# A change to a kernel

A Trainium2 kernel in raw Bass. Each change is traced through the code before it is run; then its result is given, and at the end why.

## The inputs

From the reference program:

~~~python
kernel_name = 'mk_gnn_resnorm_d4_gnn_r64_590b6a'
~~~

The reference program's inputs, by name, type and shape:

~~~text
x: float32 [50000, 256]
src: int32 [25000]
dst: int32 [25000]
edge_type_16: int32 [25000]
edge_type_24: int32 [25000]
edge_weight: float32 [25000]
L0_gnn_W: float32 [256, 512]
L0_gnn_gamma: float32 [256]
L0_gnn_beta: float32 [256]
L1_gnn_W1: float32 [16, 64, 4, 4]
L1_gnn_root1: float32 [256, 256]
L1_gnn_bias1: float32 [256]
L1_gnn_W2: float32 [16, 64, 4, 4]
L1_gnn_root2: float32 [256, 256]
L1_gnn_bias2: float32 [256]
L2_gnn_relation_emb: float32 [24, 256]
L2_gnn_fc_w: float32 [256, 512]
L2_gnn_fc_b: float32 [256]
L3_gnn_W1: float32 [256, 256]
L3_gnn_b1: float32 [256]
L3_gnn_W2: float32 [256, 256]
L3_gnn_b2: float32 [256]
~~~

## The kernel

This version passes the check below. Parts that the changes do not touch are left out, as marked.

~~~python
from contextlib import ExitStack
import numpy as np
import concourse.bass as bass
from concourse import mybir
F32 = mybir.dt.float32
BF16 = mybir.dt.bfloat16
F16 = mybir.dt.float16
I32 = mybir.dt.int32
ALU = mybir.AluOpType
ACT = mybir.ActivationFunctionType
AX = mybir.AxisListType
P = 128
N_NODES, D, N_EDGES = 50000, 256, 25000
TILES = -(-N_NODES // P)
ROWS = TILES * P
RING = 8
# ... lines 17 to 21 left out
ITEMS = ITEM_CHUNKS * P
R1, R2 = 16, 24
GROUP = 32
K3 = 3 * GROUP
# ... lines 26 to 28 left out
OTHER, NODE, KIND, WEIGHT = range(4)
LOAD, STORE, LAST = range(3)
class Graph:
    def __init__(self, sb, name):
        self.meta = sb(f"{name}_meta", [P, ITEMS, 4], F32)
        self.keep = sb(f"{name}_keep", [P, ITEMS], F32)
        self.share = sb(f"{name}_share", [P, ITEMS], F32)
        self.table = sb(f"{name}_table", [1, 3, ITEMS], I32)
        self.groups = sb(f"{name}_groups", [1, 1], I32)
# ... lines 38 to 40 left out
def at(group, offset):
    return group * RING + offset, offset % RING, group + offset // RING
class Phase:
# ... lines 44 to 54 left out
    def sb(self, name, shape, dt):
        return self.ctx.enter_context(self.nc.sbuf_tensor(f"{self.name}_{name}", shape, dt))
    def ps(self, name, shape, dt=F32):
        return self.ctx.enter_context(self.nc.psum_tensor(f"{self.name}_ps_{name}", shape, dt))
# ... lines 59 to 66 left out
def load_groups(eng, graph):
    return eng.value_load(graph.groups[0:1, 0:1], min_val=1, max_val=-(-MAX_ITEMS // RING))
def move_tiles(sp, graph, s, tiles, source, result, target, residual=None, lead=0):
# ... lines 70 to 76 left out
        sp.dma_start(tiles[:, slot, :], source[bass.ds(row, P), :]).then_inc(s["in_x"][slot], 16)
# ... lines 78 to 84 left out
    rows = rows_of(load_regs, LOAD, 0)
    for k in range(RING):
        load(rows[k], k)
    groups = load_groups(sp, graph)
    rows = rows_of(load_regs, LOAD, RING)
    for k in range(lead):
        load(rows[k], k, k + 1)
    with sp.Fori(0, groups) as g:
        rows, next_rows = rows_of(store_regs, STORE, g * RING), rows_of(load_regs, LOAD, (g + 1) * RING + lead)
        for k in range(RING):
            item = g * RING + k
            if lead:
                load(next_rows[k], (k + lead) % RING, item + (lead + 1))
            sp.wait_ge(s["out_ready"], item + 1)
            sp.dma_start(target[bass.ds(rows[k], P), :], result[:, k, :]).then_inc(s["stored"][k], 16)
            if not lead:
                load(next_rows[k], k, item + 1)
    for slot in range(RING):
        sp.wait_ge(s["stored"][slot], (groups + 1) * 16)
        sp.sem_inc(s["passed"], 1)
# ... lines 105 to 111 stand in the diff
        pool.memset(gathered[:, slot, :], 0.0).then_inc(s["g_zeroed"], 1)
    pool.wait_ge(s["g_zeroed"], RING)
    if gathered.shape[2] > D:
        for slot in range(RING):
            pool.memset(gathered[:, slot, D:], 1.0).then_inc(s["g_zeroed"], 1)
        pool.wait_ge(s["g_zeroed"], 2 * RING)
    def gather(item, slot):
        pool.tensor_copy(index[:, slot, :], graph.meta[:, bass.ds(item, 1), OTHER].bitcast(I32))\
            .then_inc(s["index_copied"], 1)
        pool.wait_ge(s["index_copied"], item + 1)
        pool.sem_inc(s["passed"], 1)
        pool.indirect_dma_start(gathered[:, slot, 0:D], None, source[0:N_NODES, :],
                                bass.IndirectOffsetOnAxis(ap=index[:, slot, :], axis=0),
                                bounds_check=limit, oob_is_err=False).then_inc(s["in_g"][slot], 16)
# ... lines 126 to 134 stand in the diff
    for slot in range(extra):
        pool.wait_ge(s[s["g_last"]], groups * RING + slot + 1)
        pool.sem_inc(s["passed"], 1)
        gather((groups + 1) * RING + slot, slot)
    for slot in range(RING):
        pool.wait_ge(s["in_g"][slot], (groups + 1 + (slot < extra)) * 16)
        pool.sem_inc(s["passed"], 1)
def ring_sems(ph, x_done, g_done="g_done", residual=False):
    s = {k: ph.sem(k) for k in ("zeroed", "out_ready", "passed", "g_zeroed", "index_copied")}
    s["in_x"] = [ph.sem(f"in_x{k}") for k in range(RING)]
    s["in_g"] = [ph.pool_dma_sem(f"in_g{k}") for k in range(RING)]
    s["stored"] = [ph.sem(f"stored{k}") for k in range(RING)]
    if residual:
        s["in_res"] = [ph.sem(f"in_res{k}") for k in range(RING)]
        s["res_done"] = ph.sem("res_done")
    s["name"], s["x_done"], s["g_last"] = ph.name, x_done, g_done
# ... lines 151 to 154 left out
    def step(self, instruction):
        self.count += 1
        instruction.then_inc(self.sem, 1)
        self.eng.wait_ge(self.sem, self.count)
# ... lines 159 to 162 left out
        self.iota_kind = sb("iota_kind", [P, K3], F32)
# ... lines 164 to 171 left out
        self.ident = sb("ident", [P, P], F32)
        self.ident_b = sb("ident_b", [P, P], BF16)
        self.before = sb("before", [P, P], BF16)
        self.not_before = sb("not_before", [P, P], BF16)
def make_constants(nc, c):
    with Phase(nc, "const") as ph:
        made, numbered, spared = ph.sem("made"), ph.sem("numbered"), ph.sem("spared")
# ... lines 179 to 228 left out
        s_hot, s_hist, s_start = ph.sem("hot"), ph.sem("hist"), ph.sem("start")
# ... lines 230 to 264 left out
                def make(column, k, sem):
                    for o in range(2):
                        a = dve.snap(column + o * (EC + 1)) if not isinstance(column, int) else column + o * (EC + 1)
                        dve.tensor_scalar(onehot[0:EP, o, k, :], c.iota16[0:EP, :], flat(bucket)[:, bass.ds(a, 1)], None,
                                          ALU.is_equal).then_inc(sem, 1)
# ... lines 270 to 436 left out
def pass_wait(eng, s, sem, value):
    eng.wait_ge(sem, value)
    eng.sem_inc(s["passed"], 1)
def one_hot(dve, c, graph, out, item, weight, sem):
    dve.tensor_scalar(out, c.iota[:, 0:P], graph.meta[:, bass.ds(item, 1), NODE],
                      weight, ALU.is_equal, ALU.mult).then_inc(sem, 1)
class Pair:
    def __init__(self, group, n):
        self.number = group * PAIRS + n
        self.item = group * RING + 2 * n
        self.slot = 2 * n % RING
        self.lap = group + n // PAIRS
        self.both = slice(self.slot, self.slot + 2)
    def each(self):
        return [(self.item + q, self.slot + q) for q in range(2)]
    def wait(self, eng, sem):
        eng.wait_ge(sem, self.number + 1)
    def wait_items(self, eng, sem):
        eng.wait_ge(sem, self.item + 2)
def run_pairs(eng, graph, steps):
    groups = load_groups(eng, graph)
    for n in range(-max(ahead for _, ahead in steps), 0):
        for step, ahead in steps:
# ... lines 460 to 467 left out
        self.sum, self.minus_mean, self.squares, self.sd, self.scale, self.bias = (
            ph.sb(f"{name}_{k}", [P, RING], F32) for k in ("sum", "minus_mean", "squares", "sd", "scale", "bias"))
        self.junk = ph.sb(f"{name}_junk", [P, 2, D], F32)
        self.centred, self.squared, self.rooted, self.scaled, self.shifted = (
            ph.sem(f"{name}_{k}") for k in ("centred", "squared", "rooted", "scaled", "shifted"))
        self.eps = eps
    def centre(self, dve, pair):
        dve.tensor_scalar(self.minus_mean[:, pair.both], self.sum[:, pair.both], -1.0 / D, None, ALU.mult)\
            .then_inc(self.centred, 1)
# ... lines 477 to 484 left out
    def invert(self, dve, pair):
        pair.wait(dve, self.rooted)
        dve.reciprocal(self.scale[:, pair.both], self.sd[:, pair.both]).then_inc(self.scaled, 1)
    def shift(self, dve, pair):
        pair.wait(dve, self.scaled)
        dve.tensor_tensor(self.bias[:, pair.both], self.minus_mean[:, pair.both], self.scale[:, pair.both], ALU.mult)\
            .then_inc(self.shifted, 1)
    def apply(self, act, s, pair, result, values):
        pass_wait(act, s, self.shifted, pair.number + 1)
        for _, k in pair.each():
            act.wait_ge(s["stored"][k], (pair.lap + 1) * 16)
            act.activation(result[:, k, :], values[:, k, :], ACT.Identity, scale=self.scale[:, k:k + 1],
                           bias=self.bias[:, k:k + 1]).then_inc(s["out_ready"], 1)
def mean_layer(nc, c, graph, w, gamma, beta, eps, x_in, x_out):
    with Phase(nc, "l0") as ph:
        x, gathered, agg_t, x_t, products, scaled, shifted, summed, result = (
            ph.sb(k, [P, RING, D], F32) for k in ("x", "gathered", "agg_t", "x_t", "products", "scaled", "shifted",
                                                  "summed", "result"))
        index = ph.sb("index", [P, RING, 1], I32)
        hot = ph.sb("hot", [P, RING, P], F32)
        ps_a = [ph.ps(f"a{k}", [P, 2 * D])[:, 0:D] for k in range(2)]
        ps_x = [ph.ps(f"x{k}", [P, 2 * D])[:, 0:D] for k in range(2)]
        ps_b = [ph.ps(f"b{k}", [P, 2 * D])[:, 0:D] for k in range(4)]
        s = ring_sems(ph, "summed", "a_done")
# ... lines 509 to 520 left out
                def make(pair):
                    for j, k in pair.each():
                        one_hot(dve, c, graph, hot[:, k, :], j, graph.meta[:, bass.ds(j, 1), WEIGHT], s["made"])
# ... lines 524 to 554 left out
                dve.sem_inc(s["acc"], 1)
# ... lines 556 to 561 left out
                def evacuate(pair):
                    for j, k in pair.each():
                        act.wait_ge(s["turned"], j + 1)
                        act.copy(x_t[:, k, :], ps_x[k % 2]).then_inc(s["xt"], 1)
# ... lines 566 to 583 left out
                def turn(pair):
                    for j, k in pair.each():
                        pe.wait_ge(s["in_x"][k], (pair.lap + 1) * 16)
                        for f in range(2):
                            last = pe.transpose(ps_x[k % 2][:, f * P:(f + 1) * P], x[:, k, f * P:(f + 1) * P], c.ident[:])
                        last.then_inc(s["turned"], 1)
# ... lines 590 to 605 left out
        self.st, self.ag, self.dev, self.inv = (ph.sem(f"{name}_{k}") for k in ("st", "ag", "dev", "inv"))
    def moments(self, dve, s, values, j, p):
        dve.bn_stats(self.stats[:, p, :], values).then_inc(self.st, 1)
        pass_wait(dve, s, self.st, j + 1)
        dve.bn_aggr(self.mv[:, p, :], self.stats[:, p, :]).then_inc(self.ag, 1)
    def deviation(self, act, eps, j, p):
        act.wait_ge(self.ag, j + 1)
        act.activation(self.sd[:, p:p + 1], self.mv[:, p, 1:2], ACT.Sqrt, bias=eps[:]).then_inc(self.dev, 1)
    def inverse(self, dve, j, p):
        dve.wait_ge(self.dev, j + 1)
        dve.reciprocal(self.rs[:, p:p + 1], self.sd[:, p:p + 1]).then_inc(self.inv, 1)
    def apply(self, dve, out, values, p):
        return dve.tensor_scalar(out, values, self.mv[:, p, 0:1], self.rs[:, p:p + 1], ALU.subtract, ALU.mult)
def count_edges(nc, c, graph, node_rows):
    HALF = RING // 2
    with Phase(nc, "count") as ph:
        hot = ph.sb("hot", [P, RING, P], BF16)
        kind = ph.sb("kind", [P, RING, R1], BF16)
        window = ph.sb("window", [P, R1, ITEMS], F32)
        total = ph.sb("total", [P, R1, ITEMS], F32)
# ... lines 626 to 633 left out
        s = {k: ph.sem(k) for k in ("made", "counted", "taken", "zeroed", "passed", "turned", "named", "named_out",
                                    "summed", "hot_t", "kind2", "looked", "own", "shared", "chain", "last")}
        row_in = [ph.sem(f"row{h}") for h in range(2)]
        with nc.Block() as block:
# ... lines 638 to 654 left out
                    sp.sem_inc(s["passed"], 1)
# ... lines 656 to 660 left out
                def make(item, half):
                    for q in range(HALF):
                        dve.tensor_scalar(hot[:, half * HALF + q, :], c.iota16[:, 0:P],
                                          graph.meta[:, bass.ds(item + q, 1), NODE], None, ALU.is_equal)
                    kinds(kind[:, half * HALF:(half + 1) * HALF, :], item, HALF).then_inc(s["made"], 1)
# ... lines 666 to 675 left out
                dve.sem_inc(s["passed"], 1)
# ... lines 677 to 682 left out
                    dve.sem_inc(s["passed"], 1)
# ... lines 684 to 718 left out
            def _(pe):
# ... lines 720 to 724 left out
                with pe.Fori(0, groups) as g:
                    for half in range(2):
                        pe.wait_ge(s["made"], g * 2 + half + 1)
                        pe.wait_ge(s["taken"], g * 2 + half + 1)
                        for q in range(HALF):
                            k = half * HALF + q
                            last = pe.matmul(ps_c[half][:, q * R1:(q + 1) * R1], hot[:, k, :], kind[:, k, :],
                                             start=True, stop=True)
                        last.then_inc(s["counted"], 1)
                regs = [pe.alloc_register(f"last{k}") for k in range(RING)]
                pe.wait_ge(s["summed"], 1)
                with pe.Fori(0, (groups + 1) // 2) as pair:
                    for h in range(2):
                        g = pair * 2 + h
                        pe.load(regs, graph.table[0:1, LAST, bass.ds(g * RING, RING)])
                        pass_wait(pe, s, s["hot_t"], g + 1)
                        for k in range(RING):
                            item = pe.snap(regs[k], min_val=0, max_val=ITEMS - 1)
                            last = pe.matmul(ps_e[h][:, k * R1:(k + 1) * R1], hot_t[:, h, k, :],
                                             total[:, :, bass.ds(item, 1)].rearrange("p r k -> p (r k)"), start=True, stop=True)
# ... lines 745 to 1043 stand in the diff
LN_SCALE = 16
class InverseRoot:
    def __init__(self, ph, name):
        self.v = ph.sb(f"{name}_v", [P, 2], F32)
        self.log = ph.sb(f"{name}_log", [P, 2], F32)
        self.y = ph.sb(f"{name}_y", [P, 2], F32)
        self.a = ph.sb(f"{name}_a", [P, 2], F32)
        self.b = ph.sb(f"{name}_b", [P, 2], F32)
        self.root = ph.sb(f"{name}_root", [P, 2], F32)
        self.have_v, self.logged, self.first, self.s_a, self.s_b, self.done = (
            ph.sem(f"{name}_{k}") for k in ("have_v", "logged", "first", "s_a", "s_b", "done"))
    def guess(self, act, shift, j, p):
        act.wait_ge(self.have_v, j + 1)
        act.activation(self.log[:, p:p + 1], self.v[:, p:p + 1], ACT.Ln, scale=float(2 ** LN_SCALE)).then_inc(self.logged, 1)
        act.wait_ge(self.logged, j + 1)
        act.activation(self.y[:, p:p + 1], self.log[:, p:p + 1], ACT.Exp, scale=-0.5, bias=shift[:])\
            .then_inc(self.first, 1)
    def refine(self, dve, j, p):
        y, q = self.y[:, p:p + 1], slice(p, p + 1)
        dve.wait_ge(self.first, j + 1)
# ... lines 1064 to 1068 left out
def attention_hop(nc, c, graph, name, head_w, tail_w, shift, x_in, x_out, residual=None):
    last_hop = residual is not None
    with Phase(nc, name) as ph:
        x = ph.sb("x", [P, RING, D], F32)
        res = ph.sb("res", [P, RING, D], F32) if last_hop else None
        gathered = ph.sb("gathered", [P, RING, D + 1], F32)
        index = ph.sb("index", [P, RING, 1], I32)
        kind = ph.sb("kind", [P, RING, GROUP], F32)
        mask = ph.sb("mask", [P, RING, P], BF16)
        kind_t = ph.sb("kind_t", [GROUP, 2, P], F32)
        x_t = ph.sb("x_t", [P, 2, D], F32)
# ... lines 1080 to 1088 left out
        sums = ph.sb("sums", [P, 4], F32)
# ... lines 1090 to 1094 left out
        squares = ph.sb("squares", [P, D], F32)
        total_sq = ph.sb("total_sq", [P, 2], F32)
        summed = ph.sb("summed", [P, 2, D], F32) if last_hop else None
        result = ph.sb("result", [P, RING, D], F32)
        restart = ph.sb("restart", [P, ITEMS], F32)
        ps_x = ph.ps("x", [P, 2 * D])
        ps_k = ph.ps("k", [P, 2 * D])
        ps_h = ph.ps("h", [P, 2 * D])
        ps_w = ph.ps("w", [P, 2 * D])
# ... lines 1104 to 1111 left out
        inv = InverseRoot(ph, "inv")
        if last_hop:
            s["summed"] = ph.sem("summed")
# ... lines 1115 to 1124 left out
                def make(j, k, lap):
                    dve.tensor_scalar(kind[:, k, :], c.iota[:, 0:GROUP], graph.meta[:, bass.ds(j, 1), KIND], None,
                                      ALU.is_equal)
                    dve.tensor_scalar(mask[:, k, :], c.iota[:, 0:P], graph.meta[:, bass.ds(j, 1), NODE], MASK,
                                      ALU.not_equal, ALU.mult).then_inc(s["made"], 1)
# ... lines 1130 to 1236 left out
                def evacuate(j, k, lap):
                    act.wait_ge(s["turned"], j + 1)
                    act.copy(x_t[:, k % 2, :], ps_x[:, 0:D]).then_inc(s["xt"], 1)
                    act.copy(kind_t[:, k % 2, :], ps_k[0:GROUP, 0:P]).then_inc(s["kt"], 1)
# ... lines 1241 to 1246 left out
                def measure(j, k, lap):
                    act.wait_ge(s["y"], j + 1)
                    act.activation(squares[:], y[:, k % 2, :], ACT.Square, accum_out=total_sq[:, k % 2:k % 2 + 1])\
                        .then_inc(s["squared"], 1)
                    inv.guess(act, shift, j, k % 2)
# ... lines 1252 to 1293 left out
                def transpose(j, k, lap):
                    pe.wait_ge(s["expo"], j + 1)
                    pe.transpose(ps_t[:, 0:P], expo[:, k % 4, 0:P], c.ident[:]).then_inc(s["t_done"], 1)
# ... lines 1297 to 1316 left out
        self.root = [sb(f"root{k}", [P, 2, D], F32) for k in range(2)]
        self.table = [sb(f"blocks{k}", [K3, 4 * D], BF16) for k in range(2)]
        self.bias = [sb(f"l1_bias{k}", [P, D], F32) for k in range(2)]
# ... lines 1320 to 1323 left out
        self.eps = sb("eps", [P, 1], F32)
        self.shift = sb("shift", [P, 1], F32)
# ... lines 1326 to 1401 left out
        def sb(name, shape, dt):
            return ctx.enter_context(nc.sbuf_tensor(name, shape, dt))
# ... lines 1404 to 1448 left out
~~~

## The check

Each version is built for the chip and then run in the instruction-level simulator with its race detector on. The run must end, and the outputs must be finite and agree with the reference within bounds. A version can fail by a data race, a semaphore race, a deadlock, NaN or inf, wrong values, a read of memory that it has not written, or a refusal by the build. The simulator fills memory that was never written with NaN and refuses most reads of bytes that still belong to an earlier tile.

## Change 1, to the kernel above

~~~diff
--- before.py
+++ after.py
@@ -105,7 +105,7 @@
         for sem in (s["in_x"][slot],) if residual is None else (s["in_x"][slot], s["in_res"][slot]):
             sp.wait_ge(sem, (groups + 1 + (slot < lead)) * 16)
             sp.sem_inc(s["passed"], 1)
-def gather_rows(pool, graph, s, index, gathered, source, extra=0):
+def gather_rows(pool, graph, s, index, gathered, source, extra=0, more=None):
     limit = pool.alloc_register(f"limit_{s['name']}")
     pool.reg_mov(limit, N_NODES - 1)
     for slot in range(RING):
@@ -126,9 +126,15 @@
     for k in range(RING):
         gather(k, k)
     groups = load_groups(pool, graph)
+    if more:
+        step, ahead = more
+        for n in range(ahead):
+            step(Pair(0, n))
     with pool.Fori(0, groups) as g:
         for k in range(RING):
             item, slot, _ = at(g, k)
+            if more and k % 2 == 0:
+                step(Pair(g, k // 2 + ahead))
             pool.wait_ge(s[s["g_last"]], item + 1)
             pool.sem_inc(s["passed"], 1)
             gather(item + RING, slot)
@@ -745,299 +751,262 @@
                         last.then_inc(s["looked"], 1)
 def relation_layer(nc, c, graph, name, root, table, bias, eps, x_in, x_out, residual=None):
     with Phase(nc, name) as ph:
-        x = ph.sb("x", [P, RING, D], F32)
-        res = None if residual is None else ph.sb("res", [P, RING, D], F32)
-        gathered = ph.sb("gathered", [P, RING, D], F32)
+        x, gathered, x_t, total, biased, result = (
+            ph.sb(k, [P, RING, D], F32) for k in ("x", "gathered", "x_t", "total", "biased", "result"))
+        res, summed = (None, None) if residual is None else (ph.sb(k, [P, RING, D], F32) for k in ("res", "summed"))
         index = ph.sb("index", [P, RING, 1], I32)
-        hot = ph.sb("hot", [P, 2, P], F32)
+        hot = ph.sb("hot", [P, RING, P], F32)
         kind = ph.sb("kind", [P, RING, K3], BF16)
         first = ph.sb("first", [P, RING], F32)
-        kind_t = ph.sb("kind_t", [K3, 2, P], BF16)
-        x_t = ph.sb("x_t", [P, 2, D], F32)
-        part = ph.sb("part", [P, 4, D], F32)
-        message = ph.sb("message", [P, 2, 2, D], F32)
-        total = ph.sb("total", [P, 2, D], F32)
-        biased = ph.sb("biased", [P, 4, D], F32)
-        summed = ph.sb("summed", [P, 2, D], F32)
-        result = ph.sb("result", [P, RING, D], F32)
-        ps_x = [ph.ps(f"x{k}", [P, 2 * D])[:, 0:D] for k in range(2)]
+        kind_t = ph.sb("kind_t", [K3, RING, P], BF16)
+        part = ph.sb("part", [P, 2, 4, D], F32)
+        message = ph.sb("message", [P, 4, 2, D], F32)
+        ps_x = ph.ps("x", [P, 2, D])
         ps_k = ph.ps("k", [P, 4 * D], BF16)
-        ps_w = ph.ps("w", [P, 4 * D])
-        ps_b = [ph.ps(f"b{k}", [P, 2 * D])[:, 0:D] for k in range(2)]
-        s = ring_sems(ph, "a_done", "multiplied", residual is not None)
-        for k in ("made_kind", "made_hot", "a_done", "xt", "kt", "w_done", "multiplied", "message", "b_done", "total",
-                  "biased"):
+        ps_w = [ph.ps(f"w{k}", [P, 4 * D]) for k in range(2)]
+        ps_b = [ph.ps(f"b{k}", [P, 2, D]) for k in range(2)]
+        s = ring_sems(ph, "turned", "multiplied", residual is not None)
+        for k in ("made_kind", "made_hot", "turned", "xt", "kt", "w_done", "multiplied", "message", "b_done", "total",
+                  "biased", "summed"):
             s[k] = ph.sem(k)
-        norm = OldNorm(ph, s, "norm") if residual is not None else None
+        norm = Norm(ph, "norm", eps) if residual is not None else None
         with nc.Block() as block:
             @block.sync
             def _(sp):
-                move_tiles(sp, graph, s, x, x_in, result, x_out, None if residual is None else (res, residual))
+                move_tiles(sp, graph, s, x, x_in, result, x_out, None if residual is None else (res, residual), lead=4)
             @block.gpsimd
             def _(pool):
-                gather_rows(pool, graph, s, index, gathered, x_in)
+                def add_bias(pair):
+                    for j, k in pair.each():
+                        if residual is None:
+                            pool.wait_ge(s["total"], j + 2)
+                            pool.sem_inc(s["passed"], 1)
+                            pool.tensor_tensor(biased[:, k, :], total[:, k, :], bias[:], ALU.add).then_inc(s["biased"], 1)
+                        else:
+                            pool.wait_ge(s["in_res"][k], (pair.lap + 1) * 16)
+                            pool.sem_inc(s["passed"], 1)
+                            pool.tensor_tensor(biased[:, k, :], res[:, k, :], bias[:], ALU.add).then_inc(s["res_done"], 1)
+                gather_rows(pool, graph, s, index, gathered, x_in, more=(add_bias, 0 if residual is None else 3))
             @block.vector
             def _(dve):
-                def make_kind(j, k, lap):
-                    dve.tensor_scalar(first[:, k:k + 1], graph.keep[:, bass.ds(j, 1)], -1.0, 1.0, ALU.mult, ALU.add)
-                    dve.tensor_scalar(kind[:, k, :], c.iota_kind[:], graph.meta[:, bass.ds(j, 1), KIND], None,
-                                      ALU.is_equal).then_inc(s["made_kind"], 1)
-                def make_hot(j, k, lap):
-                    one_hot(dve, c, graph, hot[:, k % 2, :], j, graph.share[:, bass.ds(j, 1)], s["made_hot"])
-                def multiply(j, k, lap):
-                    dve.wait_ge(s["in_g"][k], (lap + 1) * 16)
-                    dve.wait_ge(s["w_done"], j + 1)
-                    rows = gathered[:, k, :].rearrange("p (b i) -> p i b", i=4).unsqueeze(3).broadcast_to([P, 4, 64, 4])
-                    dve.tensor_tensor(part[:].rearrange("p i (b o) -> p i b o", o=4), rows,
-                                      ps_w[:].rearrange("p (i b o) -> p i b o", i=4, o=4), ALU.mult)\
-                        .then_inc(s["multiplied"], 1)
-                    dve.wait_ge(s["multiplied"], j + 1)
-                    dve.tensor_tensor(message[:, k % 2, :, :], part[:, 0:2, :], part[:, 2:4, :], ALU.add)\
-                        .then_inc(s["message"], 1)
-                def finish(j, k, lap):
-                    p = k % 2
-                    dve.wait_ge(s["b_done"], j + 1)
-                    dve.scalar_tensor_tensor(total[:, p, :], total[:, 1 - p, :], graph.keep[:, bass.ds(j, 1)],
-                                             ps_b[p], ALU.mult, ALU.add).then_inc(s["total"], 1)
-                    make_hot(*at_plus(j, k, lap, 2))
-                    dve.wait_ge(s["total"], j + 1)
-                    dve.tensor_tensor(biased[:, k % 4, :], total[:, p, :], bias[:], ALU.add).then_inc(s["biased"], 1)
-                    if residual is not None:
-                        dve.wait_ge(s["in_res"][k], (lap + 1) * 16)
-                        dve.wait_ge(s["biased"], j + 1)
-                        dve.tensor_tensor(summed[:, p, :], biased[:, k % 4, :], res[:, k, :], ALU.add)\
-                            .then_inc(s["res_done"], 1)
-                        dve.wait_ge(s["res_done"], j + 1)
-                        norm.moments(dve, s, summed[:, p, :], j, p)
-                def normalise(j, k, lap):
-                    norm.inverse(dve, j, k % 2)
-                    dve.wait_ge(s["stored"][k], (lap + 1) * 16)
-                    dve.wait_ge(norm.inv, j + 1)
-                    norm.apply(dve, result[:, k, :], summed[:, k % 2, :], k % 2).then_inc(s["out_ready"], 1)
+                def make_kind(pair):
+                    dve.tensor_scalar(first[:, pair.both], graph.keep[:, bass.ds(pair.item, 2)], -1.0, 1.0, ALU.mult, ALU.add)
+                    for j, k in pair.each():
+                        dve.tensor_scalar(kind[:, k, :], c.iota_kind[:], graph.meta[:, bass.ds(j, 1), KIND], None,
+                                          ALU.is_equal).then_inc(s["made_kind"], 1)
+                def make_hot(pair):
+                    for j, k in pair.each():
+                        one_hot(dve, c, graph, hot[:, k, :], j, graph.share[:, bass.ds(j, 1)], s["made_hot"])
+                def multiply(pair):
+                    if not isinstance(pair.number, int) or pair.number > 0:
+                        pass_wait(dve, s, s["message"], pair.item)
+                    for j, k in pair.each():
+                        dve.wait_ge(s["in_g"][k], (pair.lap + 1) * 16)
+                        dve.wait_ge(s["w_done"], j + 1)
+                        rows = gathered[:, k, :].rearrange("p (b i) -> p i b", i=4).unsqueeze(3).broadcast_to([P, 4, 64, 4])
+                        dve.tensor_tensor(part[:, k % 2].rearrange("p i (b o) -> p i b o", o=4), rows,
+                                          ps_w[k % 2][:].rearrange("p (i b o) -> p i b o", i=4, o=4), ALU.mult)\
+                            .then_inc(s["multiplied"], 1)
+                def add_parts(pair):
+                    for j, k in pair.each():
+                        dve.wait_ge(s["multiplied"], j + 1)
+                        dve.tensor_tensor(message[:, k % 4], part[:, k % 2, 0:2, :], part[:, k % 2, 2:4, :], ALU.add)\
+                            .then_inc(s["message"], 1)
+                def add_up(pair):
+                    pass_wait(dve, s, s["b_done"], pair.number + 1)
+                    for j, k in pair.each():
+                        dve.wait_ge(s["total"], j + 1)
+                        dve.scalar_tensor_tensor(total[:, k, :], total[:, (k - 1) % RING, :],
+                                                 graph.keep[:, bass.ds(j, 1)], ps_b[k // 2 % 2][:, k % 2, :],
+                                                 ALU.mult, ALU.add).then_inc(s["total"], 1)
+                def add_residual(pair):
+                    pass_wait(dve, s, s["res_done"], pair.item + 2)
+                    for j, k in pair.each():
+                        dve.wait_ge(s["total"], j + 2)
+                        dve.scalar_tensor_tensor(summed[:, k, :], total[:, k, :], 1.0, biased[:, k, :], ALU.mult, ALU.add,
+                                                 accum_out=norm.sum[:, k:k + 1]).then_inc(s["summed"], 1)
+                def centre(pair):
+                    pair.wait_items(dve, s["summed"])
+                    norm.centre(dve, pair)
                 dve.memset(total[:], 0.0).then_inc(s["zeroed"], 1)
                 dve.memset(result[:], 0.0).then_inc(s["zeroed"], 1)
                 dve.wait_ge(s["zeroed"], 2)
-                groups = load_groups(dve, graph)
-                for k in range(RING):
-                    make_kind(*at(0, k))
-                make_hot(*at(0, 0))
-                make_hot(*at(0, 1))
-                multiply(*at(0, 0))
-                multiply(*at(0, 1))
-                finish(*at(0, 0))
-                with dve.Fori(0, groups) as g:
-                    for k in range(RING):
-                        multiply(*at(g, k + 2))
-                        finish(*at(g, k + 1))
-                        if residual is not None:
-                            normalise(*at(g, k))
-                        make_kind(*at(g + 1, k))
+                dve.sem_inc(s["total"], 1)
+                if residual is None:
+                    run_pairs(dve, graph, ((add_up, 1), (multiply, 3), (make_hot, 3), (add_parts, 3), (make_kind, 6)))
+                else:
+                    run_pairs(dve, graph, ((add_up, 1), (multiply, 3), (add_residual, 1), (make_hot, 3), (add_parts, 3),
+                                           (lambda p: norm.invert(dve, p), 0), (make_kind, 6),
+                                           (lambda p: norm.shift(dve, p), 0), (centre, 1)))
             @block.scalar
             def _(act):
-                def evacuate(j, k, lap):
-                    act.wait_ge(s["a_done"], j + 1)
-                    act.copy(kind_t[:, k % 2, :], ps_k[0:K3, 0:P]).then_inc(s["kt"], 1)
-                    act.activation(x_t[:, k % 2, :], ps_x[k % 2], ACT.Copy, scale=first[:, k:k + 1])\
-                        .then_inc(s["xt"], 1)
-                groups = load_groups(act, graph)
-                evacuate(*at(0, 0))
-                evacuate(*at(0, 1))
-                evacuate(*at(0, 2))
-                if residual is not None:
-                    norm.deviation(act, eps, 0, 0)
-                with act.Fori(0, groups) as g:
-                    for k in range(RING):
-                        j = g * RING + k
-                        evacuate(*at(g, k + 3))
-                        if residual is not None:
-                            norm.deviation(act, eps, j + 1, (k + 1) % 2)
-                        else:
-                            act.wait_ge(s["stored"][k], (g + 1) * 16)
-                            act.wait_ge(s["biased"], j + 1)
-                            act.activation(result[:, k, :], biased[:, k % 4, :], ACT.Relu).then_inc(s["out_ready"], 1)
+                def evacuate(pair):
+                    pair.wait(act, s["turned"])
+                    act.copy(kind_t[:, pair.both, :], ps_k[0:K3, 0:2 * P].rearrange("p (k n) -> p k n", n=P))\
+                        .then_inc(s["kt"], 1)
+                    for j, k in pair.each():
+                        act.activation(x_t[:, k, :], ps_x[:, k % 2, :], ACT.Copy, scale=first[:, k:k + 1])\
+                            .then_inc(s["xt"], 1)
+                def relu(pair):
+                    for j, k in pair.each():
+                        act.wait_ge(s["stored"][k], (pair.lap + 1) * 16)
+                        act.wait_ge(s["biased"], j + 1)
+                        act.activation(result[:, k, :], biased[:, k, :], ACT.Relu).then_inc(s["out_ready"], 1)
+                if residual is None:
+                    run_pairs(act, graph, ((evacuate, 5), (relu, 0)))
+                else:
+                    run_pairs(act, graph, ((lambda p: norm.spread(act, p, summed), 0), (evacuate, 5),
+                                           (lambda p: norm.apply(act, s, p, result, summed), 0)))
             @block.tensor
             def _(pe):
-                def turn(j, k, lap):
-                    pe.wait_ge(s["made_kind"], j + 1)
-                    pe.transpose(ps_k[0:K3, 0:P], kind[:, k, :], c.ident_b[:])
-                    pe.wait_ge(s["in_x"][k], (lap + 1) * 16)
-                    for f in range(2):
-                        last = pe.transpose(ps_x[k % 2][:, f * P:(f + 1) * P], x[:, k, f * P:(f + 1) * P], c.ident[:])
-                    last.then_inc(s["a_done"], 1)
-                def blocks(j, k, lap):
-                    pe.wait_ge(s["kt"], j + 1)
-                    if not isinstance(j, int) or j > 0:
-                        pe.wait_ge(s["multiplied"], j)
-                    for h in range(2):
-                        last = pe.matmul(ps_w[:, h * 2 * D:(h + 1) * 2 * D], kind_t[:, k % 2, :],
-                                         table[:, h * 2 * D:(h + 1) * 2 * D], start=True, stop=True)
-                    last.then_inc(s["w_done"], 1)
-                def products(j, k, lap):
-                    pe.wait_ge(s["made_hot"], j + 1)
-                    pe.wait_ge(s["xt"], j + 1)
-                    for f in range(2):
-                        pe.matmul(ps_b[k % 2], x_t[:, k % 2, f * P:(f + 1) * P], root[:, f, :], start=(f == 0), stop=False)
-                    pe.wait_ge(s["message"], j + 1)
-                    for i in range(2):
-                        last = pe.matmul(ps_b[k % 2], hot[:, k % 2, :], message[:, k % 2, i, :], start=False, stop=(i == 1))
+                def turn(pair):
+                    if not isinstance(pair.number, int) or pair.number > 0:
+                        pe.wait_ge(s["xt"], pair.item)
+                    for j, k in pair.each():
+                        pe.wait_ge(s["made_kind"], j + 1)
+                        pe.transpose(ps_k[0:K3, k % 2 * P:(k % 2 + 1) * P], kind[:, k, :], c.ident_b[:])
+                        pe.wait_ge(s["in_x"][k], (pair.lap + 1) * 16)
+                        for f in range(2):
+                            last = pe.transpose(ps_x[:, k % 2, f * P:(f + 1) * P], x[:, k, f * P:(f + 1) * P], c.ident[:])
+                    last.then_inc(s["turned"], 1)
+                def blocks(pair):
+                    pair.wait(pe, s["kt"])
+                    for j, k in pair.each():
+                        if not isinstance(pair.number, int) or pair.number > 0:
+                            pe.wait_ge(s["multiplied"], j - 1)
+                        for h in range(2):
+                            last = pe.matmul(ps_w[k % 2][:, h * 2 * D:(h + 1) * 2 * D], kind_t[:, k, :],
+                                             table[:, h * 2 * D:(h + 1) * 2 * D], start=True, stop=True)
+                        last.then_inc(s["w_done"], 1)
+                def products(pair):
+                    pair.wait_items(pe, s["made_hot"])
+                    pair.wait_items(pe, s["message"])
+                    for j, k in pair.each():
+                        sums = ps_b[k // 2 % 2][:, k % 2, :]
+                        for f in range(2):
+                            pe.matmul(sums, x_t[:, k, f * P:(f + 1) * P], root[:, f, :], start=(f == 0), stop=False)
+                        for i in range(2):
+                            last = pe.matmul(sums, hot[:, k, :], message[:, k % 4, i, :], start=False, stop=(i == 1))
                     last.then_inc(s["b_done"], 1)
-                groups = load_groups(pe, graph)
-                turn(*at(0, 0))
-                blocks(*at(0, 0))
-                turn(*at(0, 1))
-                products(*at(0, 0))
-                blocks(*at(0, 1))
-                turn(*at(0, 2))
-                with pe.Fori(0, groups) as g:
-                    for k in range(RING):
-                        products(*at(g, k + 1))
-                        blocks(*at(g, k + 2))
-                        turn(*at(g, k + 3))
-def at_plus(j, k, lap, more):
-    return j + more, (k + more) % RING, lap + (k + more) // RING
+                run_pairs(pe, graph, ((products, 2), (turn, 5), (blocks, 4)))
 def interaction_layer(nc, c, graph, w1, w2, bias, eps, x_in, x_out):
     with Phase(nc, "l3") as ph:
-        x = ph.sb("x", [P, RING, D], F32)
-        gathered = ph.sb("gathered", [P, RING, D], F32)
+        x, gathered, agg_t, x_t, mix_t, biased, leaky, summed, result = (
+            ph.sb(k, [P, RING, D], F32) for k in ("x", "gathered", "agg_t", "x_t", "mix_t", "biased", "leaky", "summed",
+                                                  "result"))
         index = ph.sb("index", [P, RING, 1], I32)
-        hot = ph.sb("hot", [P, 2, P], F32)
-        agg_t = ph.sb("agg_t", [P, 2, D], F32)
-        mix_t = ph.sb("mix_t", [P, 2, D], F32)
-        x_t = ph.sb("x_t", [P, 2, D], F32)
-        biased = ph.sb("biased", [P, 2, D], F32)
-        leaky = ph.sb("leaky", [P, 2, D], F32)
-        squares = ph.sb("squares", [P, D], F32)
-        length = ph.sb("length", [P, 3, 2], F32)
-        summed = ph.sb("summed", [P, 2, D], F32)
-        result = ph.sb("result", [P, RING, D], F32)
+        hot = ph.sb("hot", [P, RING, P], F32)
+        squares = ph.sb("squares", [P, 2, D], F32)
+        square_sum, length, guarded, inverse = (ph.sb(k, [P, RING], F32) for k in ("square_sum", "length", "guarded",
+                                                                                   "inverse"))
         ps_a = [ph.ps(f"a{k}", [P, 2 * D])[:, 0:D] for k in range(2)]
         ps_x = [ph.ps(f"x{k}", [P, 2 * D])[:, 0:D] for k in range(2)]
-        ps_b = [ph.ps(f"b{k}", [P, 2 * D])[:, 0:D] for k in range(2)]
-        s = ring_sems(ph, "summed")
-        for k in ("made", "a_done", "g_done", "acc", "xt", "mix", "b_done", "biased", "leaky", "squared", "rooted",
+        ps_b = [ph.ps(f"b{k}", [P, 2 * D])[:, 0:D] for k in range(4)]
+        s = ring_sems(ph, "summed", "a_done")
+        for k in ("made", "turned", "a_done", "acc", "xt", "mix", "b_done", "biased", "leaky", "squared", "rooted",
                   "guarded", "inverted", "summed"):
             s[k] = ph.sem(k)
-        norm = OldNorm(ph, s, "norm")
+        norm = Norm(ph, "norm", eps)
         with nc.Block() as block:
             @block.sync
             def _(sp):
-                move_tiles(sp, graph, s, x, x_in, result, x_out)
+                move_tiles(sp, graph, s, x, x_in, result, x_out, lead=2)
             @block.gpsimd
             def _(pool):
-                gather_rows(pool, graph, s, index, gathered, x_in)
+                gather_rows(pool, graph, s, index, gathered, x_in, extra=2)
             @block.vector
             def _(dve):
-                def make(j, k, lap):
-                    one_hot(dve, c, graph, hot[:, k % 2, :], j, graph.meta[:, bass.ds(j, 1), WEIGHT], s["made"])
-                def accumulate(j, k, lap):
-                    p = k % 2
-                    dve.wait_ge(s["a_done"], j + 1)
-                    dve.scalar_tensor_tensor(agg_t[:, p, :], agg_t[:, 1 - p, :], graph.keep[:, bass.ds(j, 1)], ps_a[p],
-                                             ALU.mult, ALU.add).then_inc(s["acc"], 1)
-                    make(*at_plus(j, k, lap, 2))
-                    dve.wait_ge(s["xt"], j + 1)
-                    dve.wait_ge(s["acc"], j + 1)
-                    dve.scalar_tensor_tensor(mix_t[:, p, :], x_t[:, p, :], 1.0, agg_t[:, p, :], ALU.add, ALU.mult)\
-                        .then_inc(s["mix"], 1)
-                def activate(j, k, lap):
-                    p = k % 2
-                    dve.wait_ge(s["b_done"], j + 1)
-                    dve.tensor_tensor(biased[:, p, :], ps_b[p], bias[:], ALU.add).then_inc(s["biased"], 1)
-                    dve.wait_ge(s["biased"], j + 1)
-                    dve.scalar_tensor_tensor(leaky[:, p, :], biased[:, p, :], 0.2, biased[:, p, :], ALU.mult, ALU.max)\
-                        .then_inc(s["leaky"], 1)
-                def add(j, k, lap):
-                    p = k % 2
-                    dve.wait_ge(s["rooted"], j + 1)
-                    dve.tensor_scalar(length[:, 1, p:p + 1], length[:, 1, p:p + 1], 1e-12, None, ALU.max)\
+                def make(pair):
+                    for j, k in pair.each():
+                        one_hot(dve, c, graph, hot[:, k, :], j, graph.meta[:, bass.ds(j, 1), WEIGHT], s["made"])
+                def accumulate(pair):
+                    for j, k in pair.each():
+                        pass_wait(dve, s, s["a_done"], j + 1)
+                        dve.wait_ge(s["acc"], j + 1)
+                        dve.scalar_tensor_tensor(agg_t[:, k, :], agg_t[:, (k - 1) % RING, :],
+                                                 graph.keep[:, bass.ds(j, 1)], ps_a[k % 2], ALU.mult, ALU.add)\
+                            .then_inc(s["acc"], 1)
+                        one_hot(dve, c, graph, hot[:, (k + 2) % RING, :], j + 2, graph.meta[:, bass.ds(j + 2, 1), WEIGHT],
+                                s["made"])
+                def mix(pair):
+                    pair.wait_items(dve, s["xt"])
+                    for j, k in pair.each():
+                        dve.wait_ge(s["acc"], j + 2)
+                        dve.scalar_tensor_tensor(mix_t[:, k, :], x_t[:, k, :], 1.0, agg_t[:, k, :], ALU.add, ALU.mult)\
+                            .then_inc(s["mix"], 1)
+                def activate(pair):
+                    for j, k in pair.each():
+                        dve.wait_ge(s["b_done"], j + 1)
+                        dve.tensor_tensor(biased[:, k, :], ps_b[k % 4], bias[:], ALU.add).then_inc(s["biased"], 1)
+                    for j, k in pair.each():
+                        dve.wait_ge(s["biased"], j + 1)
+                        dve.scalar_tensor_tensor(leaky[:, k, :], biased[:, k, :], 0.2, biased[:, k, :], ALU.mult, ALU.max)\
+                            .then_inc(s["leaky"], 1)
+                def guard(pair):
+                    pair.wait(dve, s["rooted"])
+                    dve.tensor_scalar(guarded[:, pair.both], length[:, pair.both], 1e-12, None, ALU.max)\
                         .then_inc(s["guarded"], 1)
-                    dve.wait_ge(s["guarded"], j + 1)
-                    dve.reciprocal(length[:, 2, p:p + 1], length[:, 1, p:p + 1]).then_inc(s["inverted"], 1)
-                    dve.wait_ge(s["inverted"], j + 1)
-                    dve.scalar_tensor_tensor(summed[:, p, :], leaky[:, p, :], length[:, 2, p:p + 1], x[:, k, :],
-                                             ALU.mult, ALU.add).then_inc(s["summed"], 1)
-                    dve.wait_ge(s["summed"], j + 1)
-                    norm.moments(dve, s, summed[:, p, :], j, p)
-                def normalise(j, k, lap):
-                    norm.inverse(dve, j, k % 2)
-                    dve.wait_ge(s["stored"][k], (lap + 1) * 16)
-                    dve.wait_ge(norm.inv, j + 1)
-                    norm.apply(dve, result[:, k, :], summed[:, k % 2, :], k % 2).then_inc(s["out_ready"], 1)
+                def invert(pair):
+                    pair.wait(dve, s["guarded"])
+                    dve.reciprocal(inverse[:, pair.both], guarded[:, pair.both]).then_inc(s["inverted"], 1)
+                def add(pair):
+                    pair.wait(dve, s["inverted"])
+                    for j, k in pair.each():
+                        dve.scalar_tensor_tensor(summed[:, k, :], leaky[:, k, :], inverse[:, k:k + 1], x[:, k, :],
+                                                 ALU.mult, ALU.add, accum_out=norm.sum[:, k:k + 1]).then_inc(s["summed"], 1)
+                def centre(pair):
+                    pair.wait_items(dve, s["summed"])
+                    norm.centre(dve, pair)
                 dve.memset(agg_t[:], 0.0).then_inc(s["zeroed"], 1)
                 dve.memset(result[:], 0.0).then_inc(s["zeroed"], 1)
                 dve.wait_ge(s["zeroed"], 2)
-                groups = load_groups(dve, graph)
-                make(*at(0, 0))
-                make(*at(0, 1))
-                accumulate(*at(0, 0))
-                accumulate(*at(0, 1))
-                activate(*at(0, 0))
-                accumulate(*at(0, 2))
-                activate(*at(0, 1))
-                add(*at(0, 0))
-                with dve.Fori(0, groups) as g:
-                    for k in range(RING):
-                        accumulate(*at(g, k + 3))
-                        activate(*at(g, k + 2))
-                        add(*at(g, k + 1))
-                        normalise(*at(g, k))
+                dve.sem_inc(s["acc"], 1)
+                make(Pair(0, 0))
+                run_pairs(dve, graph, ((guard, 1), (mix, 3), (invert, 1), (activate, 2), (add, 1),
+                                       (lambda p: norm.invert(dve, p), 0), (lambda p: norm.shift(dve, p), 0),
+                                       (accumulate, 5), (centre, 1)))
             @block.scalar
             def _(act):
-                def evacuate(j, k, lap):
-                    act.wait_ge(s["a_done"], j + 1)
-                    act.copy(x_t[:, k % 2, :], ps_x[k % 2]).then_inc(s["xt"], 1)
-                def measure(j, k, lap):
-                    p = k % 2
-                    act.wait_ge(s["leaky"], j + 1)
-                    act.activation(squares[:], leaky[:, p, :], ACT.Square, accum_out=length[:, 0, p:p + 1])\
-                        .then_inc(s["squared"], 1)
-                    act.wait_ge(s["squared"], j + 1)
-                    act.activation(length[:, 1, p:p + 1], length[:, 0, p:p + 1], ACT.Sqrt).then_inc(s["rooted"], 1)
-                groups = load_groups(act, graph)
-                evacuate(*at(0, 0))
-                evacuate(*at(0, 1))
-                measure(*at(0, 0))
-                evacuate(*at(0, 2))
-                measure(*at(0, 1))
-                norm.deviation(act, eps, 0, 0)
-                with act.Fori(0, groups) as g:
-                    for k in range(RING):
-                        evacuate(*at(g, k + 3))
-                        measure(*at(g, k + 2))
-                        norm.deviation(act, eps, g * RING + k + 1, (k + 1) % 2)
+                def evacuate(pair):
+                    for j, k in pair.each():
+                        act.wait_ge(s["turned"], j + 1)
+                        act.copy(x_t[:, k, :], ps_x[k % 2]).then_inc(s["xt"], 1)
+                def measure(pair):
+                    for j, k in pair.each():
+                        act.wait_ge(s["leaky"], j + 1)
+                        act.activation(squares[:, k % 2, :], leaky[:, k, :], ACT.Square, accum_out=square_sum[:, k:k + 1])\
+                            .then_inc(s["squared"], 1)
+                    pair.wait_items(act, s["squared"])
+                    act.activation(length[:, pair.both], square_sum[:, pair.both], ACT.Sqrt).then_inc(s["rooted"], 1)
+                run_pairs(act, graph, ((lambda p: norm.spread(act, p, summed), 0), (measure, 2), (evacuate, 4),
+                                       (lambda p: norm.apply(act, s, p, result, summed), 0)))
             @block.tensor
             def _(pe):
-                def gather_sum(j, k, lap):
-                    pe.wait_ge(s["in_g"][k], (lap + 1) * 16)
-                    pe.wait_ge(s["made"], j + 1)
-                    for f in range(2):
-                        last = pe.matmul(ps_a[k % 2][:, f * P:(f + 1) * P], gathered[:, k, f * P:(f + 1) * P],
-                                         hot[:, k % 2, :], start=True, stop=True)
-                    last.then_inc(s["g_done"], 1)
-                    pe.wait_ge(s["in_x"][k], (lap + 1) * 16)
-                    for f in range(2):
-                        last = pe.transpose(ps_x[k % 2][:, f * P:(f + 1) * P], x[:, k, f * P:(f + 1) * P], c.ident[:])
-                    last.then_inc(s["a_done"], 1)
-                def product(j, k, lap):
-                    pe.wait_ge(s["acc"], j + 1)
-                    pe.wait_ge(s["xt"], j + 1)
-                    for i in range(2):
-                        pe.matmul(ps_b[k % 2], x_t[:, k % 2, i * P:(i + 1) * P], w1[:, i, :], start=(i == 0), stop=False)
-                    pe.wait_ge(s["mix"], j + 1)
-                    for i in range(2):
-                        last = pe.matmul(ps_b[k % 2], mix_t[:, k % 2, i * P:(i + 1) * P], w2[:, i, :], start=False,
-                                         stop=(i == 1))
-                    last.then_inc(s["b_done"], 1)
-                groups = load_groups(pe, graph)
-                gather_sum(*at(0, 0))
-                gather_sum(*at(0, 1))
-                product(*at(0, 0))
-                gather_sum(*at(0, 2))
-                product(*at(0, 1))
-                with pe.Fori(0, groups) as g:
-                    for k in range(RING):
-                        gather_sum(*at(g, k + 3))
-                        product(*at(g, k + 2))
+                def gather_sum(pair):
+                    for j, k in pair.each():
+                        pe.wait_ge(s["in_g"][k], (pair.lap + 1) * 16)
+                        pe.wait_ge(s["made"], j + 1)
+                        for f in range(2):
+                            last = pe.matmul(ps_a[k % 2][:, f * P:(f + 1) * P], gathered[:, k, f * P:(f + 1) * P],
+                                             hot[:, k, :], start=True, stop=True)
+                        last.then_inc(s["a_done"], 1)
+                def turn(pair):
+                    for j, k in pair.each():
+                        pe.wait_ge(s["in_x"][k], (pair.lap + 1) * 16)
+                        for f in range(2):
+                            last = pe.transpose(ps_x[k % 2][:, f * P:(f + 1) * P], x[:, k, f * P:(f + 1) * P], c.ident[:])
+                        last.then_inc(s["turned"], 1)
+                def product(pair):
+                    pair.wait_items(pe, s["xt"])
+                    for j, k in pair.each():
+                        for i in range(2):
+                            pe.matmul(ps_b[k % 4], x_t[:, k, i * P:(i + 1) * P], w1[:, i, :], start=(i == 0), stop=False)
+                        pe.wait_ge(s["mix"], j + 1)
+                        for i in range(2):
+                            last = pe.matmul(ps_b[k % 4], mix_t[:, k, i * P:(i + 1) * P], w2[:, i, :], start=False,
+                                             stop=(i == 1))
+                        last.then_inc(s["b_done"], 1)
+                run_pairs(pe, graph, ((product, 3), (turn, 4), (gather_sum, 5)))
 MASK = -1e30
 FLOOR = -1e29
 TINY = 1e-24
~~~

### Trace

1. Hunks in order.
- `gather_rows` gains `more=None`. With it, Pool runs `step(Pair(0, n))` before the loop and one `step` per two items inside it.
- `relation_layer` is rewritten in pairs. `x, gathered, x_t, total, biased, result, hot, kind_t` get 8 slots, `part` 2, `message` 4. `ps_x` is one bank for both items, with `ps_k`, two `ps_w` and two `ps_b`. The x-release semaphore becomes `"turned"` and `move_tiles` gets `lead=4`. The bias add moves to Pool, and `OldNorm` becomes `Norm`.
- `at_plus` is removed.
- `interaction_layer` is rewritten in pairs. It uses 8-slot buffers, `ps_b` x4, `lead=2`, `extra=2`, x released by `summed` and gathers by `a_done`.

2. PSUM space. Relation: `ps_x` is 2*256*4 = 2048 bytes, 1 bank. `ps_k` is 1024 bf16 = 1 bank. Each `ps_w` is 4096 bytes, so 4 banks together. `ps_b` takes 2. The total is 8 of 8. Interaction: 2 + 2 + 4 = 8. Both fit.

3. SBUF. Relation with residual: 8 ring buffers of 8 KiB = 64 KiB, hot 4, kind 1.5, kind_t 2, part 8, message 8, junk 2, about 90 KiB plus the constants. `mean_layer` already holds about 80 KiB next to the same constants, and `count_edges` holds two `[P, R1, ITEMS]` fp32 tensors. The full total cannot be formed, but nothing printed comes near 208 KiB.

4. Operands. Pool's `add_bias` reads `total`, `res` and `bias` and writes `biased`, all SBUF, which is legal for an engine without PSUM access. DVE's `multiply` and `add_up` have one PSUM input each. Each matmul output is at most 512 fp32 in one bank: `ps_w[k % 2][:, h*512:(h+1)*512]` is exactly one bank.

5. Can the two accumulation groups in one `ps_b` bank clear each other? For q=0 all four matmuls are issued before q=1's `start`. That start clears bits, not data, and group 0 is complete, so its sums stand. Matmuls complete in program order.

6. Is `ps_b` reused safely? `products` of pair n waits for `message` of pair n. In one DVE trip `add_up` (pair n-2, ahead 1) precedes `add_parts` (pair n, ahead 3), and DVE is a FIFO, so the reads of that bank come first. `add_parts` also follows the waits of that trip. No failure is visible here.

7. `ps_x` and `ps_k`: `turn` waits `xt >= pair.item`, so both earlier copies of `ps_x` are done, and the `kt` copy sits before them on ScalarE's strict FIFO. `first` is rewritten for pair n+6 after `multiply` of pair n+3 has waited `w_done`. That needs `kt` of pair n+3, which follows the `xt` copies of pair n+2 on ScalarE. This closes.

8. Pool in the no-residual case: `add_bias` waits `total >= j + 2`. `dve.sem_inc(s["total"], 1)` gives the 1, and `add_up` adds one per item, so item j finished means j+2. The counts agree.

9. Units of the release semaphore. `move_tiles` calls `load(rows[k], k, k + 1)` in the lead and `load(next_rows[k], (k + lead) % RING, item + (lead + 1))` in the loop. The third argument counts items. Lines 70 to 76 and 78 to 84, with all of `load` but its `sp.dma_start` of x, are left out. Does it wait on `s[s["x_done"]]` for that count? The previous relation layer had `a_done` incremented once per item with `lead=0`, and gave `load` the count item+1. The rewritten interaction layer also gives it a per-item `summed`. So the count is likely in items.

10. How is `turned` counted now? In relation's `turn`, `last.then_inc(s["turned"], 1)` stands after the `for j, k` loop, so it is one per pair. `evacuate` agrees with that: `pair.wait(act, s["turned"])` waits for number+1. Interaction's `turned` is incremented inside its loop, but is not its x_done.

11. Trips by hand on SP, `lead=4`. Items 0..7 load freely. The lead loads items 8..11 with waits for `turned` 1..4. Pairs 0..3 use items 0..7, so these are met, although early. In the loop with g=0:
- k=0 waits `turned >= 5`: pair 4 (items 8, 9) is loaded. It then loads item 12.
- k=1 waits 6: pair 5 (items 10, 11) is loaded. It then loads item 13.
- k=2 waits 7: pair 6 (items 12, 13) is loaded. It then loads item 14.
- k=3 waits 8: pair 7 needs items 14 and 15. Item 15 is what this very load would bring after its wait.

PE's `turn` of pair 7 waits `in_x[7] >= 32`, which only item 15's DMA supplies. SP waits for PE and PE waits for SP.

12. Could another increment help? No other line increments `turned`. Over the whole run there are 4G+5 increments, while the last loop load asks for 8(G-1)+7+5 = 8G+4. For G >= 1 that is more than will ever exist. With 391 tiles of nodes G is at least 49, so the loop does run. The early waits of step 11 are looser in meaning only: `turned >= 1` means items 0 and 1 are both turned, which is stricter than needed, so there is no overwrite race on x.

13. Interaction, briefly: `accumulate` (ahead 5) makes hot for j+2 after `make(Pair(0, 0))`. Gathers reach (G+1)*8+2 items against pairs up to 4G+4, that is 8G+10 items, equal. x with `lead=2` reaches 8G+10 items against `turn` pairs up to 4G+3. `summed` is per item. No count fails there, and it runs after the relation layers.

14. Weighing: the builder sees legal shapes and full but fitting PSUM. No race was found ahead of the stall. The first relation layer stalls in its first group on every schedule, with SP waiting for `turned` 8 and PE for item 15. The one inference is that the unseen `load` waits on its third argument as given, which the former per-item `a_done` suggests. The forecast is a deadlock.

Verdict before the run: it deadlocks (chance of passing: 7 in 100).

### Result

The version failed with a data race.

~~~text
RaceCondition: Single-core race (core 0)
WRITE(l1a_biased) without proper synchronization with prior op READ(l1a_biased) which is Activation instruction #2545, but this WRITE is only synchronized with Activation instructions through #2544.
Prior Instruction I-4505 : ACT Activation wait:S[l1a_biased]>=R[Activation_tmp_4502] out=[dt.float32@l1a_result_set+256:[[2048, 128], [1, 256]]] in=[dt.float32@l1a_biased_set+256:[[2048, 128], [1, 256]], 0, 1, 0] func=ActivationFunctionType.Relu  update:S[l1a_out_ready]++1
Current Instruction I-3875 :  PL TensorTensor out=[dt.float32@l1a_biased_set+256:[[2048, 128], [1, 256]]] in=[dt.float32@l1a_total_set+256:[[2048, 128], [1, 256]], dt.float32@l1_bias0_set:[[256, 128], [1, 256]]] op=AluOpType.add  update:S[l1a_biased]++1
  F
~~~

## Trying a fix

The message pairs ScalarE's `Relu` read of `l1a_biased` (#2545) with Pool's `TensorTensor` write at element offset 256, which is slot 1. Item 9 overwrites item 1 there. In `add_bias`, Pool waits only for `total >= j + 2`. That path reaches `turn` of pair 6, whose item 13 SP loads after `out_ready >= 1`; hence #2544, item 0's relu, is covered and item 1's is not. The `pool.tensor_tensor` lines moved from DVE set it off. With a residual, DVE's read of `biased` eight items back is equally unordered. Both need a release; `stored[k] >= (lap + 1) * 16` follows either reader and is never negative. Separately, steps 10 to 12 show per-pair `turned` starving SP's item-counted waits, which this earlier race hid; `xt` counts items and follows the transposes.

~~~diff
--- before.py
+++ after.py
@@ -766,5 +766,5 @@
         ps_w = [ph.ps(f"w{k}", [P, 4 * D]) for k in range(2)]
         ps_b = [ph.ps(f"b{k}", [P, 2, D]) for k in range(2)]
-        s = ring_sems(ph, "turned", "multiplied", residual is not None)
+        s = ring_sems(ph, "xt", "multiplied", residual is not None)
         for k in ("made_kind", "made_hot", "turned", "xt", "kt", "w_done", "multiplied", "message", "b_done", "total",
                   "biased", "summed"):
@@ -779,4 +779,5 @@
                 def add_bias(pair):
                     for j, k in pair.each():
+                        pool.wait_ge(s["stored"][k], (pair.lap + 1) * 16)
                         if residual is None:
                             pool.wait_ge(s["total"], j + 2)
~~~

Pool now writes a `biased` slot only after the result eight items earlier is stored, hence after its relu or residual sum. Its last wait asks for at most `(groups + 1) * 16`, which SP reaches. `xt` gives 8G+10 increments against 8G+4 asked. The added order on Pool closes no cycle: store i needs `res_done` for item i+4, which needs store i-4. The remaining risks are the unseen first stores and body of `load`, and a race in the rewritten layers that the stop hid. Chance of passing: 79 in 100.

The patched version passed the check.

The pass confirms that the two hunks suffice together; neither was run alone, so the stall over `turned` was never seen in a run. The patched version was not run on a chip. The second hunk, Pool's wait, cures the reported race, with somewhat more order than needed: Pool waits for the old result's store, not merely for its reader, which gives up adding the bias while that store is in flight. `xt` likewise releases `x` after ScalarE's copy rather than after the transposes. That SP's waits count items, and that the first stores supply the initial 16, rests on left-out lines. No other place is seen to need mending.

## Why change 1 failed

A write into a ring slot must be ordered after the last read of the item that held it; a wait that proves the new input ready need not do this. The rule comes from the message and the code. Before the change, DVE wrote `biased` for item j+4 after `multiply` of item j+5, whose `kt` copy followed item j's relu on ScalarE. With a residual, writer and reader were both on DVE, and DVE waited `res_done >= j + 1` right after the read.

The second fault's rule is that a wait must count in the unit in which its semaphore is raised: a wait for a number of items needs, for example, one increment per item, or a threshold converted to pairs.

The Trainium skill's architecture overview says engines synchronize only through semaphores, so a late relu on a chip could read the newer item's values.

The trace in hindsight. Step 8 stopped short. Its count is right, but it checked only that `pool.wait_ge(s["total"], j + 2)` matches the producer's count and never asked who still reads the slot being overwritten. Step 14 then said "No race was found ahead of the stall" although no step had covered reuse of `biased`. The printed ScalarE order `((evacuate, 5), (relu, 0))`, beside a Pool wait on `total` alone, shows the gap.

The arithmetic of steps 10 to 12 stands on the reading of `load` in step 9. The stall needs pair 7 turned, while the racing write needs only pairs up to 6, so the race can be met first. The stall is likely, but no run showed it. The patched version lacks it: SP now waits on `xt`, which rises once per item.

To carry over. When a stage moves to another engine and writes a ring, check for each slot both the producer's wait and a wait, its own or one reached through other waits, that proves the last reader of the slot's previous item has finished. After finding a stall, check which reuses occur before it.
